# A change to a kernel

A Trainium2 kernel in Tile for eight cores. Each change is traced through the code before it is run; then its result is given, and at the end why.

## The inputs

From the reference program:

~~~python
kernel_name = 'mk_recurrent_d2_jaxref_r4_5bc175'
~~~

The reference program's inputs, by name, type and shape, before any split over the cores:

~~~text
L0_attn_x: bfloat16 [4, 1024, 256]
L0_attn_Wz: bfloat16 [256, 256]
L0_attn_bz: bfloat16 [256]
L0_attn_Wh: bfloat16 [256, 256]
L0_attn_bh: bfloat16 [256]
L0_ffn_gate_weight: bfloat16 [16, 256]
L0_ffn_e_bias: bfloat16 [16]
L0_ffn_gate_proj: bfloat16 [16, 128, 256]
L0_ffn_up_proj: bfloat16 [16, 128, 256]
L0_ffn_down_proj: bfloat16 [16, 256, 128]
L1_attn_theta: bfloat16 [16, 16]
L1_attn_W_c: bfloat16 [256, 256]
L1_attn_b_c: bfloat16 [256]
L1_ffn_router_w: bfloat16 [16, 256]
L1_ffn_correction_bias: bfloat16 [16]
L1_ffn_gate_w: bfloat16 [16, 256, 64]
L1_ffn_up_w: bfloat16 [16, 256, 64]
L1_ffn_down_w: bfloat16 [16, 64, 256]
L1_ffn_shared_gate_w: bfloat16 [512, 256]
L1_ffn_shared_up_w: bfloat16 [512, 256]
L1_ffn_shared_down_w: bfloat16 [256, 512]
~~~

## The kernel

This version passes the check below.

~~~python
from contextlib import ExitStack
import numpy as np
import concourse.bass as bass
from concourse import mybir
from concourse.libnrt import (
    PhysicalAddress,
    get_dma_mask_from_physical,
    logical_to_physical_core_id,
)
from concourse.masks import make_identity
BF = mybir.dt.bfloat16
F32 = mybir.dt.float32
I32 = mybir.dt.int32
ACT = mybir.ActivationFunctionType
OP = mybir.AluOpType
AX = mybir.AxisListType
ENG = mybir.EngineType
MESH = ("core_a", "core_b")
GROUPS = [list(range(8))]
BIG = 3.0e38
TWO_PI = 6.283185307179586
TINY = 1.0e-30
def input_shard_spec():
    return {"L0_attn_x": (MESH, "hbm", None)}
def route(arm, rank):
    node = arm.node_id_4
    lg = arm.logical - arm.logical % 8 + rank
    src = logical_to_physical_core_id(arm.logical % 128, node & 1, trn_type="TRN2")
    dst = logical_to_physical_core_id(lg % 128, node & 1, trn_type="TRN2")
    pa = PhysicalAddress.from_phys(dst, node_id=node)
    return pa, get_dma_mask_from_physical(src, dst)
def kernel(tc, ins, outs):
    nc = tc.nc
    out = outs[0]
    x_d = ins["L0_attn_x"]
    pid = nc.partition_id()
    V, A, G, P, S = nc.vector, nc.scalar, nc.gpsimd, nc.tensor, nc.sync
    masks = np.zeros((8, 9), np.float32)
    for r in range(8):
        masks[r, r - 1 if r % 2 else 8] = 1.0
    mask_d = nc.inline_tensor(masks, name="carry_mask")
    cT_d = nc.dram_tensor("combT_scratch", [3, 16, 256], BF, kind="Internal")
    def flat(name, pat):
        return ins[name][:].rearrange(pat)
    with (
        tc.tile_pool(name="w", bufs=1) as wp,
        tc.tile_pool(name="act", bufs=1) as ap,
        tc.tile_pool(name="rot", bufs=3) as rp,
        tc.tile_pool(name="small", bufs=2) as sp,
        tc.tile_pool(name="ps", bufs=2, space=bass.MemoryType.PSUM) as pp,
        ExitStack() as order,
    ):
        order.enter_context(tc.manual_schedule())
        xt = ap.tile([128, 4, 256], BF, name="xt")
        for hf in range(2):
            A.dma_start(
                out=xt[:, 2 * hf : 2 * hf + 2, :],
                in_=x_d[0, 256 * hf : 256 * hf + 256, :].rearrange("(t p) c -> p t c", p=128),
            )
        ident = wp.tile([128, 128], BF, name="ident")
        make_identity(nc, ident[:])
        nhalf = wp.tile([128, 2], F32, name="nhalf")
        G.memset(nhalf[:], -0.5)
        junk = wp.tile([128, 512], BF, name="junk")
        V.memset(junk[:], 0.0)
        tiny = wp.tile([128, 1], F32, name="tiny")
        V.memset(tiny[:], TINY)
        warm = wp.tile([128, 1], F32, name="warm")
        A.activation(warm[:], tiny[:], ACT.Sigmoid)
        hall = ap.tile([9, 256], F32, name="hall")
        V.memset(hall[:], 2.0)
        gs = wp.tile([128, 4, 8], F32, name="gs")
        V.memset(gs[:], -BIG)
        top2 = wp.tile([128, 4, 4, 8], F32, name="top2")
        V.memset(top2[:], 2.0e38)
        top4 = wp.tile([128, 4, 2, 8], F32, name="top4")
        V.memset(top4[:], 2.0e38)
        def vec2(name):
            t = wp.tile([128, 2], BF, name=name + "_b")
            with nc.allow_non_contiguous_dma(reason="bias columns"):
                G.dma_start(out=t[:], in_=ins[name][:].rearrange("(k p) -> p k", p=128))
            return t
        def row(name, n):
            t = wp.tile([128, n], BF, name=name + "_r")
            G.dma_start(out=t[:], in_=ins[name][:].unsqueeze(0).to_broadcast([128, n]))
            return t
        gwT = wp.tile([128, 2, 16], BF, name="gwT")
        wzT = wp.tile([128, 2, 256], BF, name="wzT")
        whT = wp.tile([128, 2, 256], BF, name="whT")
        gpT = wp.tile([128, 2, 2048], BF, name="gpT")
        upT = wp.tile([128, 2, 2048], BF, name="upT")
        dnT = wp.tile([128, 1, 4096], BF, name="dnT")
        gp_f = flat("L0_ffn_gate_proj", "e i h -> (e i) h")
        up_f = flat("L0_ffn_up_proj", "e i h -> (e i) h")
        dn_f = flat("L0_ffn_down_proj", "e h i -> (e h) i")
        T_ = S.dma_start_transpose
        T_(out=gwT[:], in_=ins["L0_ffn_gate_weight"][:])
        T_(out=wzT[:], in_=ins["L0_attn_Wz"][:])
        T_(out=whT[:], in_=ins["L0_attn_Wh"][:])
        def l0_weights(lo, hi, what):
            s, s2 = slice(lo, hi), slice(2 * lo, 2 * hi)
            if "g" in what:
                T_(out=gpT[:, :, s], in_=gp_f[s, :])
                T_(out=upT[:, :, s], in_=up_f[s, :])
            if "d" in what:
                T_(out=dnT[:, :, s2], in_=dn_f[s2, :])
        l0_weights(0, 512, "g")
        l0_weights(512, 1024, "g")
        l0_weights(1024, 2048, "g")
        l0_weights(0, 1024, "d")
        l0_weights(1024, 2048, "d")
        rwT = wp.tile([128, 2, 16], BF, name="rwT")
        sgT = wp.tile([128, 2, 512], BF, name="sgT")
        suT = wp.tile([128, 2, 512], BF, name="suT")
        sdT = wp.tile([128, 4, 256], BF, name="sdT")
        wcT = wp.tile([128, 2, 256], BF, name="wcT")
        gw1 = wp.tile([128, 2, 16, 64], BF, name="gw1")
        uw1 = wp.tile([128, 2, 16, 64], BF, name="uw1")
        dw1 = wp.tile([128, 8, 256], BF, name="dw1")
        T_(out=rwT[:], in_=ins["L1_ffn_router_w"][:])
        T_(out=sgT[:], in_=ins["L1_ffn_shared_gate_w"][:])
        T_(out=suT[:], in_=ins["L1_ffn_shared_up_w"][:])
        T_(out=sdT[:], in_=ins["L1_ffn_shared_down_w"][:])
        T_(out=wcT[:], in_=ins["L1_attn_W_c"][:])
        eb_r = row("L0_ffn_e_bias", 16)
        bz_b = vec2("L0_attn_bz")
        bh_b = vec2("L0_attn_bh")
        mw = wp.tile([9, 1], F32, name="mw")
        with nc.allow_non_contiguous_dma(reason="mask column"):
            G.dma_start(out=mw[:], in_=mask_d[bass.ds(pid, 1), :].rearrange("o n -> n o"))
        cb_r = row("L1_ffn_correction_bias", 16)
        bc_r = row("L1_attn_b_c", 256)
        sel16 = wp.tile([16, 16, 128], BF, name="sel16")
        V.tensor_copy(sel16[:], ident[0:16, 0:16].unsqueeze(2).to_broadcast([16, 16, 128]))
        sel64 = wp.tile([16, 16, 64], BF, name="sel64")
        def ln_stats(src, tag, mid=None):
            st = sp.tile([128, 2, 6], F32, name="st" + tag, tag="st")
            mv = sp.tile([128, 2, 2], F32, name="mv" + tag, tag="mv")
            for t in range(2):
                V.bn_stats(out=st[:, t, :], in_=src[:, t, :])
            if mid:
                mid()
            for t in range(2):
                V.bn_aggr(out=mv[:, t, :], in_=st[:, t, :])
            rs = sp.tile([128, 2], F32, name="rs" + tag, tag="rs")
            ve = sp.tile([128, 2], F32, name="ve" + tag, tag="ve")
            V.tensor_scalar(out=ve[:], in0=mv[:, :, 1], scalar1=1e-5, scalar2=None, op0=OP.add)
            G.tensor_tensor(out=rs[:], in0=ve[:], in1=nhalf[:], op=OP.pow)
            return mv, rs
        def ln_apply(src, mv, rs, tag, dve_tiles):
            nm = sp.tile([128, 2], F32, name="nmr" + tag, tag="nmr")
            V.scalar_tensor_tensor(out=nm[:], in0=mv[:, :, 0], scalar=-1.0, in1=rs[:], op0=OP.mult, op1=OP.mult)
            xn = sp.tile([128, 2, 256], BF, name="xn" + tag, tag="xn")
            for t in range(2):
                if t in dve_tiles:
                    V.tensor_scalar(
                        out=xn[:, t, :], in0=src[:, t, :], scalar1=mv[:, t, 0:1], scalar2=rs[:, t : t + 1],
                        op0=OP.subtract, op1=OP.mult,
                    )
                else:
                    A.activation(xn[:, t, :], src[:, t, :], ACT.Identity, bias=nm[:, t : t + 1], scale=rs[:, t : t + 1])
            return xn
        def ln_transpose(xn, dst, hf, tag, eng):
            pt = pp.tile([128, 2, 2, 128], BF, name="pt" + tag, tag="m")
            for t in range(2):
                for k in range(2):
                    P.transpose(out=pt[:, k, t, :], in_=xn[:, t, 128 * k : 128 * k + 128], identity=ident[:])
            (V.tensor_copy if eng == "v" else A.copy)(
                dst[:, :, 256 * hf : 256 * hf + 256], pt[:].rearrange("p k t c -> p k (t c)")
            )
        def router_logits(xnT, wT, t0, nt, layer):
            tg = "L%d%d" % (layer, t0)
            lg = pp.tile([128, nt, 16], F32, name="lg" + tg, tag="m")
            for t in range(nt):
                for k in range(2):
                    c0 = 128 * (t0 + t)
                    P.matmul(lg[:, t, :], lhsT=xnT[:, k, c0 : c0 + 128], rhs=wT[:, k, :], start=k == 0, stop=k == 1)
            sl = sp.tile([128, nt, 16], F32, name="sl" + tg, tag="sl")
            if layer == 0:
                A.activation(sl[:], lg[:], ACT.Sigmoid)
            else:
                A.activation(sl[:], lg[:], ACT.Silu, bias=tiny[:])
            return lg, sl
        def router_pick(lg, sl, bias, t0, nt, layer):
            tg = "L%d%d" % (layer, t0)
            def T(shape, nm):
                return sp.tile(shape, F32, name=nm + tg, tag=nm)
            if layer == 0:
                sc = sl
            else:
                sc = T([128, nt, 16], "sc")
                V.tensor_scalar(out=sc[:], in0=lg[:], scalar1=TINY, scalar2=None, op0=OP.add)
                V.reciprocal(out=sc[:], in_=sc[:])
                V.tensor_tensor(out=sc[:], in0=sc[:], in1=sl[:], op=OP.mult)
            sb = T([128, nt, 16], "sb")
            V.tensor_tensor(out=sb[:], in0=sc[:], in1=bias, op=OP.add)
            v = sb[:].rearrange("p t (g a b) -> p (t g) a b", g=4, a=2, b=2)
            hi = T([128, 4 * nt, 2], "hi")
            lo = T([128, 4 * nt, 2], "lo")
            V.tensor_tensor(out=hi[:], in0=v[:, :, :, 0], in1=v[:, :, :, 1], op=OP.max)
            V.tensor_tensor(out=lo[:], in0=v[:, :, :, 0], in1=v[:, :, :, 1], op=OP.min)
            c3 = T([128, 4 * nt, 3], "c3")
            V.tensor_tensor(out=c3[:, :, 0], in0=hi[:, :, 0], in1=hi[:, :, 1], op=OP.add)
            V.tensor_tensor(out=c3[:, :, 1:3], in0=hi[:], in1=lo[:], op=OP.add)
            V.tensor_reduce(
                out=gs[:, 0:nt, 0:4], in_=c3[:].rearrange("p (t g) c -> p t g c", t=nt), axis=AX.X, op=OP.max
            )
            rep = T([128, nt, 8], "rep")
            tmp = T([128, nt, 16], "tmp")
            for t in range(nt):
                V.max(out=top2[:, t, 0, :], in_=gs[:, t, :])
            for t in range(nt):
                V.match_replace(
                    out=rep[:, t, :], in_to_replace=top2[:, t, :, 0:2], in_values=gs[:, t, :], imm_value=BIG
                )
            tv = tmp[:].rearrange("p t (g a) -> p t g a", g=4)
            sv = sb[:].rearrange("p t (g a) -> p t g a", g=4)
            if layer == 0:
                gm = T([128, nt, 4], "gm")
                V.tensor_scalar(out=gm[:], in0=rep[:, :, 0:4], scalar1=1.0e38, scalar2=None, op0=OP.is_ge)
                V.tensor_tensor(out=tv, in0=sv, in1=gm[:].unsqueeze(3).to_broadcast([128, nt, 4, 4]), op=OP.mult)
            else:
                off = T([128, nt, 4], "off")
                V.tensor_scalar(
                    out=off[:], in0=rep[:, :, 0:4], scalar1=1.0e38, scalar2=-1.0e37, op0=OP.is_lt, op1=OP.mult
                )
                V.tensor_tensor(out=tv, in0=sv, in1=off[:].unsqueeze(3).to_broadcast([128, nt, 4, 4]), op=OP.add)
            rep4 = T([128, nt, 16], "rep4")
            for t in range(nt):
                V.max(out=top4[:, t, 0, :], in_=tmp[:, t, :])
            for t in range(nt):
                V.match_replace(
                    out=rep4[:, t, :], in_to_replace=top4[:, t, :, 0:4], in_values=tmp[:, t, :], imm_value=BIG
                )
            cmb = sp.tile([128, nt, 16], BF, name="cmb" + tg, tag="cmb")
            if layer == 0:
                V.scalar_tensor_tensor(out=cmb[:], in0=rep4[:], scalar=1.0e38, in1=sc[:], op0=OP.is_ge, op1=OP.mult)
                return cmb, rep4, sc
            sel = T([128, nt, 16], "sel")
            V.scalar_tensor_tensor(out=sel[:], in0=rep4[:], scalar=1.0e38, in1=sc[:], op0=OP.is_ge, op1=OP.mult)
            den = T([128, nt], "den")
            V.tensor_reduce(out=den[:], in_=sel[:], axis=AX.X, op=OP.add)
            V.tensor_scalar(out=den[:], in0=den[:], scalar1=1e-20, scalar2=None, op0=OP.add)
            V.reciprocal(out=den[:], in_=den[:])
            V.tensor_tensor(out=cmb[:], in0=sel[:], in1=den[:].unsqueeze(2).to_broadcast([128, nt, 16]), op=OP.mult)
            return cmb
        def router_send(cmb, t0, nt, layer, tag):
            tg = "L%d%d" % (layer, t0)
            n = nt * 128
            ctp = pp.tile([16, nt, 128], BF, name="ctp" + tg, tag=tag)
            for t in range(nt):
                P.transpose(out=ctp[:, t, :], in_=cmb[:, t, :], identity=ident[:])
            ct = sp.tile([16, n], BF, name="ct" + tg, tag="ct")
            A.copy(ct[:], ctp[:].rearrange("e t c -> e (t c)"))
            if layer == 0:
                cb = rp.tile([128, 16, 256], BF, name="cb01", tag="cb0", bufs=2)
                S.dma_start(out=cT_d[2], in_=ct[:, 256:512])
                for i in range(2):
                    e = slice(8 * i, 8 * i + 8)
                    S.dma_start(out=cb[:, e, :], in_=cT_d[2, e, :].unsqueeze(0).to_broadcast([128, 8, 256]))
                return ct, cb
            if t0:
                return ct
            S.dma_start(out=cT_d[t0 // 2], in_=ct[:])
            cb = rp.tile([128, 8, 256], BF, name="cb1" + tg, tag="cb1", bufs=2)
            pr = cT_d[t0 // 2].rearrange("(j two) c -> two j c", two=2)
            for i in range(2):
                S.dma_start(out=cb[64 * i : 64 * i + 64], in_=pr[i].unsqueeze(0).to_broadcast([64, 8, 256]))
            return cb
        cbA = rp.tile([128, 16, 256], BF, name="cb00", tag="cb0", bufs=2)
        def cb_spread(j):
            pb = pp.tile([128, 2, 256], F32, name="pb", tag="m")
            for e in range(2):
                P.matmul(pb[:, e, :], lhsT=sel16[:, 2 * j + e, :], rhs=ct0[:, 0:256], start=True, stop=True)
            A.copy(cbA[:, 2 * j : 2 * j + 2, :], pb[:])
        def spread_combine(j):
            pb = pp.tile([128, 2, 256], F32, name="pb1", tag="m")
            for e in range(2):
                q = 2 * j + e
                P.matmul(
                    pb[:, e, :], lhsT=sel64[:, 2 * q : 2 * q + 2, :].rearrange("p a b -> p (a b)"), rhs=ct1[:],
                    start=True, stop=True,
                )
            hw = hws[1, 1, j]
            V.tensor_tensor(out=hw[:], in0=hw[:], in1=pb[:], op=OP.mult)
        xnT = ap.tile([128, 2, 512], BF, name="xnT")
        x1 = ap.tile([128, 4, 256], F32, name="x1")
        xn1T = ap.tile([128, 2, 512], BF, name="xn1T")
        cb1 = [None, None]
        ys = {}
        hws = {}
        gus = {}
        def gate_up(L, hf, j):
            gate_mm(L, hf, j)
            gate_act(L, hf, j)
        def gate_mm(L, hf, j):
            hs = slice(256 * hf, 256 * hf + 256)
            gu = pp.tile([128, 2, 2, 256], F32, name="gu%d" % L, tag="gu")
            for d, ws in ((0, (gpT, gw1, sgT)), (1, (upT, uw1, suT))):
                for e in range(2):
                    for k in range(2):
                        if L == 0:
                            c0 = 128 * (2 * j + e)
                            lhsT = ws[0][:, k, c0 : c0 + 128]
                        elif j < 4:
                            e0 = 4 * j + 2 * e
                            lhsT = ws[1][:, k, e0 : e0 + 2, :].rearrange("p e h -> p (e h)")
                        else:
                            c0 = 256 * (j - 4) + 128 * e
                            lhsT = ws[2][:, k, c0 : c0 + 128]
                        P.matmul(
                            gu[:, d, e, :], lhsT=lhsT, rhs=(xnT if L == 0 else xn1T)[:, k, hs], start=k == 0, stop=k == 1
                        )
            gus[L, hf, j] = gu
        def gate_act(L, hf, j):
            gu = gus[L, hf, j]
            sg = rp.tile([128, 2, 256], BF, name="sg", tag="sg")
            A.activation(sg[:], gu[:, 0], ACT.Silu)
            hw = rp.tile([128, 2, 256], BF, name="hw", tag="hw", bufs=12)
            V.tensor_tensor(out=hw[:], in0=sg[:], in1=gu[:, 1], op=OP.mult)
            hws[L, hf, j] = hw
        def combine(L, hf, j, eng):
            hw = hws[L, hf, j]
            cb = (cb0 if L == 0 else cb1)[hf]
            eng.tensor_tensor(out=hw[:], in0=hw[:], in1=cb[:, 2 * j : 2 * j + 2, :], op=OP.mult)
        def down(L, hf, j, first=False, last=False):
            if first:
                ys[L, hf] = pp.tile([128, 2, 256], F32, name="y%d_%d" % (L, hf), tag="y")
            y, hw = ys[L, hf], hws[L, hf, j]
            for e in range(2):
                if L == 0:
                    rhs = dnT[:, 0, 256 * (2 * j + e) : 256 * (2 * j + e) + 256]
                else:
                    rhs = dw1[:, 2 * j + e, :] if j < 4 else sdT[:, 2 * (j - 4) + e, :]
                for t in range(2):
                    P.matmul(
                        y[:, t, :], lhsT=hw[:, e, 128 * t : 128 * t + 128], rhs=rhs,
                        start=first and e == 0 and t == 0, stop=last and e == 1 and t == 1, skip_group_check=True,
                    )
        def cdown(L, hf, j, first=False, last=False, eng=None):
            combine(L, hf, j, eng or G)
            down(L, hf, j, first, last)
        xh = [xt[:, 0:2, :], xt[:, 2:4, :]]
        wu = pp.tile([128, 2, 512], F32, name="wu", tag="gu")
        def keep_warm(dst, n):
            for _ in range(n):
                P.matmul(dst, lhsT=ident[:], rhs=junk[:], start=True, stop=True)
        keep_warm(wu[:, 0, :], 14)
        stA = ln_stats(xh[0], "a0")
        xns = []
        stB = ln_stats(xh[1], "a1", mid=lambda: xns.append(ln_apply(xh[0], *stA, "a0", (0,))))
        ln_transpose(xns[0], xnT, 0, "a0", "v")
        gate_mm(0, 0, 0)
        ln_transpose(ln_apply(xh[1], *stB, "a1", (0,)), xnT, 1, "a1", "v")
        th_b = wp.tile([128, 2], BF, name="th_b")
        with nc.allow_non_contiguous_dma(reason="theta columns"):
            G.dma_start(
                out=th_b[:],
                in_=ins["L1_attn_theta"][:].rearrange("h d -> (h d)").rearrange("(k p) -> p k", p=128),
            )
        ebf = wp.tile([128, 4, 16], F32, name="ebf")
        hbz = wp.tile([128, 2], F32, name="hbz")
        hbh = wp.tile([128, 2], F32, name="hbh")
        bh2 = wp.tile([128, 2], F32, name="bh2")
        t1 = ap.tile([128, 2, 512], F32, name="t1")
        wh2 = wp.tile([128, 2, 256], BF, name="wh2")
        G.tensor_copy(ebf[:], eb_r[:].unsqueeze(1).to_broadcast([128, 4, 16]))
        G.tensor_scalar(out=hbz[:], in0=bz_b[:], scalar1=0.5, scalar2=None, op0=OP.mult)
        G.tensor_scalar(out=hbh[:], in0=bh_b[:], scalar1=0.5, scalar2=None, op0=OP.mult)
        G.tensor_scalar(out=bh2[:], in0=bh_b[:], scalar1=2.0, scalar2=1.0, op0=OP.mult, op1=OP.add)
        V.tensor_scalar(out=wh2[:], in0=whT[:], scalar1=2.0, scalar2=None, op0=OP.mult)
        lg0, sl0 = router_logits(xnT, gwT, 0, 4, 0)
        tt = ap.tile([128, 2, 512], F32, name="tt")
        ts = ap.tile([128, 2, 512], F32, name="ts")
        aa = ap.tile([128, 2, 512], F32, name="aa")
        bb = ap.tile([128, 2, 512], F32, name="bb")
        hh = ap.tile([128, 2, 512], F32, name="hh")
        pres = []
        for hk in range(2):
            cs = slice(128 * hk, 128 * hk + 128)
            kz = pp.tile([128, 512], F32, name="kz%d" % hk, tag="y")
            for k in range(2):
                P.matmul(kz[:], lhsT=wzT[:, k, cs], rhs=xnT[:, k, :], start=k == 0, stop=k == 1)
            pre = pp.tile([128, 512], F32, name="pre%d" % hk, tag="m")
            for k in range(2):
                P.matmul(pre[:], lhsT=wh2[:, k, cs], rhs=xnT[:, k, :], start=k == 0, stop=k == 1)
            A.activation(tt[:, hk, :], kz[:], ACT.Tanh, bias=hbz[:, hk : hk + 1], scale=0.5)
            A.activation(ts[:, hk, :], pre[:], ACT.Tanh, bias=hbh[:, hk : hk + 1], scale=0.25)
            pres.append(pre)
            G.tensor_scalar(out=aa[:, hk, :], in0=tt[:, hk, :], scalar1=-0.5, scalar2=0.5, op0=OP.mult, op1=OP.add)
            G.tensor_scalar(out=t1[:, hk, :], in0=tt[:, hk, :], scalar1=1.0, scalar2=1.0, op0=OP.mult, op1=OP.add)
            G.tensor_scalar(out=ts[:, hk, :], in0=ts[:, hk, :], scalar1=1.0, scalar2=1.0, op0=OP.mult, op1=OP.add)
        A.activation(warm[:], tiny[:], ACT.Silu)
        cmb0, sel0, sc0 = router_pick(lg0, sl0, ebf[:], 0, 4, 0)
        def gru_bits(hk):
            V.scalar_tensor_tensor(
                out=ts[:, hk, :], in0=pres[hk][:], scalar=bh2[:, hk : hk + 1], in1=ts[:, hk, :], op0=OP.add, op1=OP.max
            )
            G.tensor_tensor(out=bb[:, hk, :], in0=ts[:, hk, :], in1=t1[:, hk, :], op=OP.mult)
        def gru_scan(hk, dst, init):
            V.tensor_tensor_scan(out=dst[:, hk, :], data0=aa[:, hk, :], data1=bb[:, hk, :], initial=init, op0=OP.mult, op1=OP.add)
        def l1_weights():
            for t, n in ((gw1, "L1_ffn_gate_w"), (uw1, "L1_ffn_up_w")):
                for k in range(2):
                    S.dma_start(out=t[:, k], in_=ins[n][:, 128 * k : 128 * k + 128, :].rearrange("e p h -> p e h"))
            S.dma_start(out=dw1[:], in_=flat("L1_ffn_down_w", "e h c -> (e h) c").rearrange("(j p) c -> p j c", p=128))
        identf = wp.tile([128, 128], F32, name="identf")
        G.tensor_copy(identf[:], ident[:])
        G.tensor_copy(sel64[:], ident[0:16, 0:16].unsqueeze(2).to_broadcast([16, 16, 64]))
        cbf = wp.tile([128, 2, 16], F32, name="cbf")
        G.tensor_copy(cbf[:], cb_r[:].unsqueeze(1).to_broadcast([128, 2, 16]))
        def half_angle(src, shape, nm):
            ni = rp.tile(shape, I32, name="ni" + nm, tag="ni%d" % len(shape), bufs=2)
            V.tensor_scalar(out=ni[:], in0=src, scalar1=1.0 / TWO_PI, scalar2=None, op0=OP.mult)
            rr = rp.tile(shape, F32, name="rr" + nm, tag="rr%d" % len(shape), bufs=2)
            V.scalar_tensor_tensor(out=rr[:], in0=ni[:], scalar=-TWO_PI, in1=src, op0=OP.mult, op1=OP.add)
            return rr
        def sin_sq(rr):
            A.activation(rr[:], rr[:], ACT.Sin, scale=0.5)
            A.activation(rr[:], rr[:], ACT.Square)
        ctn = ap.tile([128, 2], F32, name="ctn")
        ctp_ = ap.tile([128, 2], F32, name="ctp_")
        pT = ap.tile([128, 2, 512], BF, name="pT")
        def cos_theta():
            rr = half_angle(th_b[:], [128, 2], "th")
            sin_sq(rr)
            V.tensor_scalar(out=ctp_[:], in0=rr[:], scalar1=-2.0, scalar2=1.0, op0=OP.mult, op1=OP.add)
            V.tensor_scalar(out=ctn[:], in0=ctp_[:], scalar1=-2.0, scalar2=None, op0=OP.mult)
        def project(rr, hf):
            sin_sq(rr)
            for k in range(2):
                A.activation(
                    pT[:, k, 256 * hf : 256 * hf + 256], rr[:, k, :], ACT.Identity,
                    scale=ctn[:, k : k + 1], bias=ctp_[:, k : k + 1],
                )
        hb = ap.tile([128, 2, 512], BF, name="hb")
        hts = [None, None]
        def h_tokens(hf):
            hT = pp.tile([128, 2, 256], BF, name="hT%d" % hf, tag="m")
            for t in range(2):
                for hk in range(2):
                    c0 = 256 * hf + 128 * t
                    P.transpose(out=hT[:, t, 128 * hk : 128 * hk + 128], in_=hb[:, hk, c0 : c0 + 128], identity=ident[:])
            hts[hf] = rp.tile([128, 2, 256], BF, name="hts", tag="hts", bufs=2)
            A.mul(hts[hf][:], hT[:], 0.25)
        def residual0(hf):
            g0 = rp.tile([128, 2, 256], BF, name="gate0", tag="gate0", bufs=2)
            for t in range(2):
                A.activation(g0[:, t, :], ys[0, hf][:, t, :], ACT.Silu, scale=rden[:, 2 * hf + t : 2 * hf + t + 1])
            x1h = x1[:, 2 * hf : 2 * hf + 2, :]
            V.tensor_tensor(out=g0[:], in0=g0[:], in1=hts[hf][:], op=OP.mult)
            V.tensor_tensor(out=x1h, in0=g0[:], in1=xh[hf], op=OP.add)
            return x1h
        hend = ap.tile([128, 2], F32, name="hend")
        hrow = ap.tile([1, 256], F32, name="hrow")
        init = ap.tile([128, 2], F32, name="init")
        pO = ap.tile([128, 2, 512], BF, name="pO")
        vO = ap.tile([128, 4, 256], BF, name="vO")
        xg = ap.tile([128, 7, 4, 256], BF, name="xg")
        rden = ap.tile([128, 4], F32, name="rden")
        gru_bits(0)
        gru_bits(1)
        gate_act(0, 0, 0)
        gate_mm(0, 0, 1)
        ct0, cbB = router_send(cmb0, 0, 4, 0, "y")
        gate_act(0, 0, 1)
        wu2 = pp.tile([128, 512], F32, name="wu2", tag="y")
        keep_warm(wu2[:], 4)
        cb0 = [cbA, cbB]
        l1_weights()
        cb_spread(0)
        keep_warm(wu2[:], 3)
        gru_scan(0, hh, 2.0)
        gate_up(0, 0, 2)
        cb_spread(1)
        cb_spread(2)
        keep_warm(wu2[:], 1)
        cb_spread(3)
        gru_scan(1, hh, 2.0)
        V.tensor_copy(hend[:], hh[:, :, 511])
        gate_up(0, 0, 3)
        hrow_p = pp.tile([1, 2, 128], F32, name="hrow_p", tag="m")
        for hk in range(2):
            P.matmul(hrow_p[:, hk, :], lhsT=hend[:, hk : hk + 1], rhs=identf[:], start=True, stop=True)
        A.copy(hrow[:], hrow_p[:].rearrange("o k c -> o (k c)"))
        cb_spread(4)
        cb_spread(5)
        cdown(0, 0, 0, first=True)
        V.scalar_tensor_tensor(out=sel0[:], in0=sel0[:], scalar=1.0e38, in1=sc0[:], op0=OP.is_ge, op1=OP.mult)
        gate_up(0, 0, 4)
        V.tensor_reduce(out=rden[:], in_=sel0[:], axis=AX.X, op=OP.add)
        combine(0, 0, 1, G)
        combine(0, 0, 2, G)
        cos_theta()
        bc_h = wp.tile([128, 2, 256], BF, name="bc_h")
        V.tensor_copy(bc_h[:, 0, :], bc_r[:])
        V.tensor_scalar(out=bc_h[:, 1, :], in0=bc_r[:], scalar1=0.5, scalar2=None, op0=OP.mult)
        with tc.collective(replica_groups=GROUPS, shared_outs=[hall[0:8, :]], sems=1) as cc:
            (recv,) = cc.sems
            inc = cc.remote_dma_broadcast_einops(hall[0:8, :], hrow[:], remote_sem=recv, repeat="R p f -> S (R p) f")
            cc.wait_inc(recv, inc, acquire=[hall[0:8, :]])
        order.close()
        order.enter_context(tc.manual_schedule(engines={ENG.PE, ENG.SP, ENG.Activation}))
        cb_spread(6)
        cb_spread(7)
        down(0, 0, 1)
        gate_up(0, 0, 5)
        V.tensor_scalar(out=rden[:], in0=rden[:], scalar1=1e-20, scalar2=None, op0=OP.add)
        down(0, 0, 2)
        gate_up(0, 0, 6)
        V.reciprocal(out=rden[:], in_=rden[:])
        cdown(0, 0, 3, eng=V)
        gate_up(0, 0, 7)
        cdown(0, 0, 4)
        gate_up(0, 1, 0)
        cdown(0, 0, 5)
        gate_up(0, 1, 1)
        init_p = pp.tile([128, 2], F32, name="init_p", tag="m")
        for hk in range(2):
            P.matmul(init_p[:, hk : hk + 1], lhsT=hall[:, 128 * hk : 128 * hk + 128], rhs=mw[:], start=True, stop=True)
        V.tensor_copy(init[:], init_p[:])
        V.tensor_copy(pO[:, 0, 0:1], init[:, 0:1])
        V.tensor_copy(vO[:, 0, 0:1], init[:, 0:1])
        gru_scan(0, hb, init[:, 0:1])
        gru_scan(1, hb, init[:, 1:2])
        cdown(0, 0, 6, eng=V)
        cdown(0, 0, 7, last=True)
        gate_up(0, 1, 2)
        gate_up(0, 1, 3)
        h_tokens(0)
        x1A = residual0(0)
        st = ln_stats(x1A, "b0")
        cdown(0, 1, 0, first=True)
        gate_up(0, 1, 4)
        cdown(0, 1, 1)
        xn = ln_apply(x1A, *st, "b0", (0,))
        gate_up(0, 1, 5)
        cdown(0, 1, 2, eng=V)
        h_tokens(1)
        gate_up(0, 1, 6)
        cdown(0, 1, 3)
        cdown(0, 1, 4)
        gate_up(0, 1, 7)
        ln_transpose(xn, xn1T, 0, "b0", "a")
        cdown(0, 1, 5, eng=V)
        lgA, slA = router_logits(xn1T, rwT, 0, 2, 1)
        cdown(0, 1, 6)
        order.close()
        order.enter_context(tc.manual_schedule(engines={ENG.PE, ENG.SP}))
        g1 = ap.tile([128, 4, 256], F32, name="g1")
        bx = ap.tile([128, 4, 256], F32, name="bx")
        def gate1(hf):
            s = slice(2 * hf, 2 * hf + 2)
            y = ys[1, hf][:]
            if hf == 0:
                A.activation(g1[:, s, :], y, ACT.Silu)
            else:
                A.activation(g1[:, s, :], y, ACT.Tanh, scale=0.5)
                V.scalar_tensor_tensor(out=g1[:, s, :], in0=g1[:, s, :], scalar=1.0, in1=y, op0=OP.add, op1=OP.mult)
            G.tensor_tensor(
                out=bx[:, s, :], in0=g1[:, s, :], in1=bc_h[:, hf, :].unsqueeze(1).to_broadcast([128, 2, 256]), op=OP.mult
            )
            G.tensor_tensor(out=bx[:, s, :], in0=bx[:, s, :], in1=x1[:, s, :], op=OP.add)
        vv = ap.tile([128, 4, 256], BF, name="vv")
        def values(kp):
            vp = pp.tile([128, 2, 256], F32, name="vp", tag="m")
            for t in range(2):
                c0 = 256 * kp + 128 * t
                for k in range(2):
                    P.matmul(vp[:, t, :], lhsT=pT[:, k, c0 : c0 + 128], rhs=wcT[:, k, :], start=k == 0, stop=k == 1)
            A.copy(vv[:, 2 * kp : 2 * kp + 2, :], vp[:])
        gate_up(1, 0, 4)
        cdown(0, 1, 7, last=True)
        x1B = residual0(1)
        st = ln_stats(x1B, "b1")
        xn = ln_apply(x1B, *st, "b1", (0,))
        gate_up(1, 0, 5)
        gate_up(1, 0, 0)
        down(1, 0, 4, first=True)
        gate_up(1, 0, 1)
        down(1, 0, 5)
        ln_transpose(xn, xn1T, 1, "b1", "v")
        rrA = half_angle(xn1T[:, :, 0:256], [128, 2, 256], "xA")
        cmbA = router_pick(lgA, slA, cbf[:], 0, 2, 1)
        gate_up(1, 0, 2)
        project(rrA, 0)
        gate_up(1, 0, 3)
        lgB, slB = router_logits(xn1T, rwT, 2, 2, 1)
        gate_up(1, 1, 4)
        cb1[0] = router_send(cmbA, 0, 2, 1, "m")
        values(0)
        rrB = half_angle(xn1T[:, :, 256:512], [128, 2, 256], "xB")
        project(rrB, 1)
        gate_up(1, 1, 5)
        cmbB = router_pick(lgB, slB, cbf[:], 2, 2, 1)
        gate_up(1, 1, 0)
        for j in range(4):
            combine(1, 0, j, V)
        down(1, 1, 4, first=True)
        gate_up(1, 1, 1)
        down(1, 1, 5)
        gate_up(1, 1, 2)
        ct1 = router_send(cmbB, 2, 2, 1, "m")
        order.close()
        order.enter_context(tc.manual_schedule(engines={ENG.PE, ENG.SP, ENG.Activation}))
        values(1)
        with tc.collective(replica_groups=GROUPS, shared_outs=[pO[:], vO[:]], sems=2, alternate_barrier_sems=True) as cc:
            for arm in tc.SwitchCoreId([ENG.Pool], n=256):
                pa, mask = route(arm, (arm.logical % 8) ^ 1)
                cc.remote_dma(
                    pO[:], pT[:], remote_sem=cc.sems[0], pid=pa.pnc, routing_id=pa.rid, dma_engine_mask=mask
                )
                cc.remote_dma(
                    vO[:], vv[:], remote_sem=cc.sems[1], pid=pa.pnc, routing_id=pa.rid, dma_engine_mask=mask
                )
                cc.wait_inc(cc.sems[0], bin(mask).count("1"), acquire=[pO[:]])
                cc.wait_inc(cc.sems[1], bin(mask).count("1"), acquire=[vO[:]])
        gate_up(1, 1, 3)
        spread_combine(0)
        spread_combine(1)
        for j in range(4):
            down(1, 0, j, last=j == 3)
        gate1(0)
        A.activation(warm[:], tiny[:], ACT.Exp)
        xo = ap.tile([128, 4, 256], BF, name="xo")
        def scores(qt):
            qs = slice(128 * qt, 128 * qt + 128)
            ss = pp.tile([128, 2, 512], F32, name="ss", tag="gu")
            for i, src in enumerate((pT, pO)):
                for k in range(2):
                    P.matmul(ss[:, i, :], lhsT=pT[:, k, qs], rhs=src[:, k, :], start=k == 0, stop=k == 1)
            mx = sp.tile([128, 1], F32, name="mx", tag="mx")
            V.tensor_reduce(out=mx[:], in_=ss[:].rearrange("p a c -> p (a c)"), axis=AX.X, op=OP.max)
            nm = sp.tile([128, 1], F32, name="nm", tag="nm")
            A.mul(nm[:], mx[:], -0.25)
            pe = rp.tile([128, 8, 128], BF, name="pe", tag="pe", bufs=2)
            sm = sp.tile([128, 1], F32, name="sm", tag="sm")
            A.activation(
                pe[:].rearrange("p a c -> p (a c)"), ss[:].rearrange("p a c -> p (a c)"), ACT.Exp,
                bias=nm[:], scale=0.25, accum_out=sm[:],
            )
            return pe, sm
        def flip(qt, pe, sm):
            pt = pp.tile([128, 8, 128], BF, name="ptp", tag="m")
            for kt in range(8):
                P.transpose(out=pt[:, kt, :], in_=pe[:, kt, :], identity=ident[:])
            pts = rp.tile([128, 8, 128], BF, name="pts", tag="pts", bufs=2)
            V.tensor_copy(pts[:, 0:4, :], pt[:, 0:4, :])
            A.copy(pts[:, 4:8, :], pt[:, 4:8, :])
            ri = sp.tile([128, 1], F32, name="ri", tag="ri")
            if qt >= 2:
                V.tensor_scalar(out=sm[:], in0=sm[:], scalar1=2.0, scalar2=None, op0=OP.mult)
            V.reciprocal(out=ri[:], in_=sm[:])
            return pts, ri
        def weigh(qt, pts, ri):
            o = pp.tile([128, 256], F32, name="o", tag="y")
            for kt in range(8):
                P.matmul(o[:], lhsT=pts[:, kt, :], rhs=(vv if kt < 4 else vO)[:, kt % 4, :], start=kt == 0, stop=kt == 7)
            on = rp.tile([128, 256], F32, name="on", tag="on", bufs=2)
            V.scalar_tensor_tensor(out=on[:], in0=o[:], scalar=ri[:], in1=g1[:, qt, :], op0=OP.mult, op1=OP.mult)
            V.tensor_tensor(out=xo[:, qt, :], in0=on[:], in1=bx[:, qt, :], op=OP.add)
        V.tensor_copy(xg[:, 0, 0, 0:1], pO[:, 0, 0:1])
        with tc.collective(replica_groups=GROUPS, shared_outs=[xg[:]], sems=4, alternate_barrier_sems=True) as cc:
            spread_combine(2)
            sc = [scores(0)]
            spread_combine(3)
            sc.append(scores(1))
            for j in range(4):
                down(1, 1, j, last=j == 3)
            gate1(1)
            fl = flip(0, *sc[0])
            for qt in range(4):
                if qt + 2 < 4:
                    sc.append(scores(qt + 2))
                nxt = flip(qt + 1, *sc[qt + 1]) if qt < 3 else None
                weigh(qt, *fl)
                fl = nxt
            of = out[:].rearrange("b s c -> (b s) c").rearrange("(r q p) c -> p r q c", r=8, q=4, p=128)
            for arm in tc.SwitchCoreId([ENG.Pool, ENG.SP], n=256):
                rank = arm.logical % 8
                if rank == 0:
                    cc.wait_entry_barrier(synchronizes=[xg[:]])
                    total = 0
                    base = arm.logical
                    for r in range(1, 8):
                        node = arm.node_id_4
                        src = logical_to_physical_core_id((base + r) % 128, node & 1, trn_type="TRN2")
                        dst = logical_to_physical_core_id(base % 128, node & 1, trn_type="TRN2")
                        total += bin(get_dma_mask_from_physical(src, dst)).count("1")
                    for qt in range(4):
                        cc.wait_inc(cc.sems[qt], total, acquire=[xg[:, :, qt, :]])
                        S.dma_start(out=of[:, 0, qt], in_=xo[:, qt, :])
                        S.dma_start(out=of[:, 1:8, qt], in_=xg[:, :, qt, :])
                else:
                    pa, mask = route(arm, 0)
                    for qt in range(4):
                        cc.remote_dma(
                            xg[:, rank - 1, qt, :], xo[:, qt, :], remote_sem=cc.sems[qt],
                            pid=pa.pnc, routing_id=pa.rid, dma_engine_mask=mask,
                        )
~~~

## The check

Each version is built for the chip and then run in the instruction-level simulator with its race detector on. The run must end, and the outputs must be finite and agree with the reference within bounds. A version can fail by a data race, a semaphore race, a deadlock, NaN or inf, wrong values, a read of memory that it has not written, or a refusal by the build. The simulator fills memory that was never written with NaN and refuses most reads of bytes that still belong to an earlier tile. Tile gives a tile its slot at its first write; tiles of one tag take their slots in the order in which the code first writes them, while other ready work may be reordered; a deadlock over slots is found when the kernel is built.

## Change 1, to the kernel above

~~~diff
--- before.py
+++ after.py
@@ -549,18 +549,20 @@
         order.enter_context(tc.manual_schedule(engines={ENG.PE, ENG.SP}))
         g1 = ap.tile([128, 4, 256], F32, name="g1")
         bx = ap.tile([128, 4, 256], F32, name="bx")
-        def gate1(hf):
+        def gate1_bias(hf):
             s = slice(2 * hf, 2 * hf + 2)
-            y = ys[1, hf][:]
-            if hf == 0:
-                A.activation(g1[:, s, :], y, ACT.Silu)
-            else:
-                A.activation(g1[:, s, :], y, ACT.Tanh, scale=0.5)
-                V.scalar_tensor_tensor(out=g1[:, s, :], in0=g1[:, s, :], scalar=1.0, in1=y, op0=OP.add, op1=OP.mult)
             G.tensor_tensor(
                 out=bx[:, s, :], in0=g1[:, s, :], in1=bc_h[:, hf, :].unsqueeze(1).to_broadcast([128, 2, 256]), op=OP.mult
             )
             G.tensor_tensor(out=bx[:, s, :], in0=bx[:, s, :], in1=x1[:, s, :], op=OP.add)
+        def gate1_act():
+            A.activation(g1[:, 2:4, :], ys[1, 1][:], ACT.Tanh, scale=0.5)
+        def gate1_rest():
+            s = slice(2, 4)
+            V.scalar_tensor_tensor(
+                out=g1[:, s, :], in0=g1[:, s, :], scalar=1.0, in1=ys[1, 1][:], op0=OP.add, op1=OP.mult
+            )
+            gate1_bias(1)
         vv = ap.tile([128, 4, 256], BF, name="vv")
         def values(kp):
             vp = pp.tile([128, 2, 256], F32, name="vp", tag="m")
@@ -620,7 +622,8 @@
         spread_combine(1)
         for j in range(4):
             down(1, 0, j, last=j == 3)
-        gate1(0)
+        A.activation(g1[:, 0:2, :], ys[1, 0][:], ACT.Silu)
+        gate1_bias(0)
         A.activation(warm[:], tiny[:], ACT.Exp)
         xo = ap.tile([128, 4, 256], BF, name="xo")
         def scores(qt):
@@ -634,7 +637,7 @@
             nm = sp.tile([128, 1], F32, name="nm", tag="nm")
             A.mul(nm[:], mx[:], -0.25)
             pe = rp.tile([128, 8, 128], BF, name="pe", tag="pe", bufs=2)
-            sm = sp.tile([128, 1], F32, name="sm", tag="sm")
+            sm = sp.tile([128, 1], F32, name="sm", tag="sm", bufs=4)
             A.activation(
                 pe[:].rearrange("p a c -> p (a c)"), ss[:].rearrange("p a c -> p (a c)"), ACT.Exp,
                 bias=nm[:], scale=0.25, accum_out=sm[:],
@@ -644,10 +647,10 @@
             pt = pp.tile([128, 8, 128], BF, name="ptp", tag="m")
             for kt in range(8):
                 P.transpose(out=pt[:, kt, :], in_=pe[:, kt, :], identity=ident[:])
-            pts = rp.tile([128, 8, 128], BF, name="pts", tag="pts", bufs=2)
+            pts = rp.tile([128, 8, 128], BF, name="pts", tag="pts", bufs=3)
             V.tensor_copy(pts[:, 0:4, :], pt[:, 0:4, :])
             A.copy(pts[:, 4:8, :], pt[:, 4:8, :])
-            ri = sp.tile([128, 1], F32, name="ri", tag="ri")
+            ri = sp.tile([128, 1], F32, name="ri", tag="ri", bufs=4)
             if qt >= 2:
                 V.tensor_scalar(out=sm[:], in0=sm[:], scalar1=2.0, scalar2=None, op0=OP.mult)
             V.reciprocal(out=ri[:], in_=sm[:])
@@ -656,25 +659,36 @@
             o = pp.tile([128, 256], F32, name="o", tag="y")
             for kt in range(8):
                 P.matmul(o[:], lhsT=pts[:, kt, :], rhs=(vv if kt < 4 else vO)[:, kt % 4, :], start=kt == 0, stop=kt == 7)
+            return o
+        def finish_tile(qt, o, fl):
+            ri = fl[1]
             on = rp.tile([128, 256], F32, name="on", tag="on", bufs=2)
             V.scalar_tensor_tensor(out=on[:], in0=o[:], scalar=ri[:], in1=g1[:, qt, :], op0=OP.mult, op1=OP.mult)
             V.tensor_tensor(out=xo[:, qt, :], in0=on[:], in1=bx[:, qt, :], op=OP.add)
         V.tensor_copy(xg[:, 0, 0, 0:1], pO[:, 0, 0:1])
+        order.close()
+        order.enter_context(tc.manual_schedule(engines={ENG.PE, ENG.SP, ENG.Activation, ENG.DVE}))
         with tc.collective(replica_groups=GROUPS, shared_outs=[xg[:]], sems=4, alternate_barrier_sems=True) as cc:
             spread_combine(2)
-            sc = [scores(0)]
             spread_combine(3)
-            sc.append(scores(1))
+            s0 = scores(0)
+            s1 = scores(1)
             for j in range(4):
                 down(1, 1, j, last=j == 3)
-            gate1(1)
-            fl = flip(0, *sc[0])
-            for qt in range(4):
-                if qt + 2 < 4:
-                    sc.append(scores(qt + 2))
-                nxt = flip(qt + 1, *sc[qt + 1]) if qt < 3 else None
-                weigh(qt, *fl)
-                fl = nxt
+            f0 = flip(0, *s0)
+            gate1_act()
+            s2 = scores(2)
+            f1 = flip(1, *s1)
+            s3 = scores(3)
+            gate1_rest()
+            w0 = weigh(0, *f0)
+            f2 = flip(2, *s2)
+            finish_tile(0, w0, f0)
+            w1 = weigh(1, *f1)
+            f3 = flip(3, *s3)
+            finish_tile(1, w1, f1)
+            finish_tile(2, weigh(2, *f2), f2)
+            finish_tile(3, weigh(3, *f3), f3)
             of = out[:].rearrange("b s c -> (b s) c").rearrange("(r q p) c -> p r q c", r=8, q=4, p=128)
             for arm in tc.SwitchCoreId([ENG.Pool, ENG.SP], n=256):
                 rank = arm.logical % 8
~~~

### Trace

**Step 1. Inventory of the hunks.**
- a: `gate1` becomes `gate1_bias(hf)` (Pool ops on `bx`), `gate1_act()` (ScalarE Tanh from `ys[1, 1]` into `g1[:, 2:4]`) and `gate1_rest()` (VectorE product, then `gate1_bias(1)`).
- b: `gate1(0)` becomes an inline Silu into `g1[:, 0:2]` plus `gate1_bias(0)`.
- c: tag `sm` goes from 2 slots to 4.
- d: `pts` goes from 2 to 3, `ri` from 2 to 4.
- e: `weigh` returns PSUM tile `o` (tag `y`); `finish_tile` does the two VectorE ops.
- f: the schedule is closed and reopened with PE, SP, Activation and DVE fixed. Both spreads now precede both scores, and the tail is unrolled by hand.

**Step 2. Hunks a and b: are the values the same?**
For half 0, Silu of `ys[1, 0][:]` lands in `g1[:, 0:2, :]`, and `gate1_bias(0)` reads that slice with `bc_h[:, 0]`. For half 1, Tanh with `scale=0.5` fills `g1[:, 2:4, :]`, then `op0=OP.add` with 1.0 and `op1=OP.mult` by `ys[1, 1][:]` gives twice silu. The half copy `bc_h[:, 1, :]` and the doubled `sm` for `qt >= 2` compensate as before. The pieces run in the order act, rest, bias, and Tile tracks each read of `g1`.
Operands: VectorE reads one PSUM tensor (`ys[1, 1]`) and one SBUF tensor. Pool reads only `g1`, `bc_h`, `bx` and `x1`, all in SBUF. These are legal.

**Step 3. Hunk e: do the names and indices agree?**
`flip` returns `pts, ri`, so `f0[0]` is `pts` and `f0[1]` is `ri`; `weigh(0, *f0)` binds both. `ri = fl[1]` picks the reciprocal. Tile by tile: 0 uses `w0, f0`; 1 uses `w1, f1`; 2 and 3 evaluate `weigh` as an argument before `finish_tile` is entered. Flips receive `s0` to `s3` with matching indices. All four `xo[:, qt, :]` are written before the `SwitchCoreId` code that sends or stores them. `bx` for tiles 2 and 3 comes from `gate1_rest()`, before their finish. No name is used before it is bound.

**Step 4. Hunks c and d: space.**
Growth is one `pts` slot of 8·128·2 = 2048 bytes, and two slots each of `sm` and `ri`, about 128 bytes if padded to 32. Added per partition with 32-byte rounding: pool `w` 58368, `act` 71840, `rot` 64640 (with `pts` at 6144), `small` about 9088. The total is 203936, against about 208 KiB = 212992 in the Trainium skill's SBUF page. About 9 KB remains, so it fits.

**Step 5. Hunk f: orders on the fixed engines.**
- PE: pb2, pb3, ss0, ss1, down(1,1,0..3), T0, ss2, T1, ss3, w0, T2, w1, T3, w2, w3.
- ScalarE: nm0, exp0, nm1, exp1, copy0, Tanh, nm2, exp2, copy1, nm3, exp3, copy2, copy3.
- VectorE: mul2, mul3, mx0, mx1, copy0, ri0, mx2, copy1, ri1, mx3, gate product, copy2, sm2, ri2, finish0, copy3, sm3, ri3, finish1, finish2, finish3.

These orders must be consistent with every slot release.

**Step 6. Does tag `gu` (2 slots) cycle?**
ss0 and ss1 replace the tiles of `gate_up(1, 1, 2)` and `gate_up(1, 1, 3)`, whose readers (Silu and the product) precede in code. ss2 needs mx0 and exp0, neither of which depends on T0. ss3 needs mx1 and exp1. All release before use.

**Step 7. Tag `m` (2 slots).**
pb2 follows the `values(1)` tile, pb0 and pb1, so it needs the multiply of spread 0; pb3 needs that of spread 1. Those multiplies were traced before the fixed DVE section and wait only on work traced before it. T0 needs mul2, T1 needs mul3. T2 needs both copies of ptp0: VectorE copy0 and ScalarE copy0, behind nothing later than T0. T3 needs both copies of ptp1, ahead of mx3 and exp3. Closed.

**Step 8. Tag `y` (2 slots): can w0 or w1 wait on a VectorE op that waits on it?**
Before it, `ys[1, 0]` and `ys[1, 1]` are live. w0 takes the slot that Silu on `ys[1, 0]` freed. w1 needs Tanh and the gate product, and the product stands on VectorE ahead of copy2, needing only Tanh. w2 needs finish0, which waits w0 and copy2's place in the queue; copy2 waits T2, which PE issues right after w0. w3 needs finish1, which stands behind copy3; copy3 waits T3, ahead of w2 on PE. No cycle.

**Step 9. SBUF rings.**
`pe` has 2 slots: exp2 needs T0, exp3 needs T1, and both transposes precede on PE. `pts` has 3: copy3 needs w0, which is before T3. `on` has 2: finish2 needs finish0's add. `sm` and `ri` have four slots for four tiles, so finish0 reads an `ri` that nothing reuses. `mx` and `nm`: the third use needs nm0 and exp0, both early. `hw` tiles are unchanged.

**Step 10. Do the first multiplies hold back the down loop?**
`down(1, 1, j)` for j = 0..3 needs multiplies 0 to 3. mul2 and mul3 head the VectorE list, and mx0 comes after them. PE issues pb2 and pb3 before ss0, so moving spread 3 up needs only `hws[1, 1, 3]`, which `gate_up(1, 1, 3)` made earlier. The accumulation into `ys[1, 1]` still starts at `down(1, 1, 4, first=True)` and ends at j = 3, ahead of Tanh.

**Step 11. Could VectorE's new fixed order stall the exchange between cores?**
`V.tensor_copy(xg[:, 0, 0, 0:1], pO[:, 0, 0:1])` waits for the peer's `pO`. The peer sends `pT` and `vv`, completed earlier by ScalarE work that does not pass through this section. The copy stands outside the new section. The sends into `xg` keep their semaphores, totals and barrier; only the time at which `xo` is ready changes. Reads of `pO` and `vO` by scores and weigh still follow `acquire`.

**Step 12. PSUM bank sharing.**
VectorE and ScalarE both read one `ptp` bank, and VectorE and ScalarE both read `ss`. The Trainium skill's PSUM page makes simultaneous access an error; these are tracked accesses to one tile, which Tile serialises. Tanh and the product on `ys[1, 1]` are joined by `g1` as well.

**Step 13. Weighing.**
The riskiest new access is w1's write into the slot of `ys[1, 1]` with VectorE order now fixed; `gate1_rest()` standing before `w0 = weigh(0, *f0)` closes it. What remains unseen is how the builder treats reopening the schedule with `ENG.DVE`, a form whose sibling calls appear throughout. The forecast is that this version passes.

Verdict before the run: it passes the check (chance of passing: 88 in 100).

### Result

The version passed the check.

## Why change 1 passed

A near version deadlocked:

~~~text
concourse.bass_interp.DeadlockException: Deadlock detected!
Tile ri_2309 (needed by I-2311, InstReciprocal from kernel.py::656) is waiting for a slot of tag 'ri' (without tag= or offset=, a tile's tag is its name) of pool 'small' (bufs=2); all of that tag's slots are held by ri_2244, ri_2271.
Tile o_2342 (needed by I-2343, InstMatmult from kernel.py::661) is waiting for a slot of tag 'y' of pool 'ps' (bufs=2); all of that tag's slots are held by o_2288, o_2315.
If the tiles on a line above must be live at the same time, raise bufs= for their tag or give some of them another tag.
[cut]
~~~

From that version to this one:

~~~diff
--- before.py
+++ after.py
@@ -638,5 +638,5 @@
             A.mul(nm[:], mx[:], -0.25)
             pe = rp.tile([128, 8, 128], BF, name="pe", tag="pe", bufs=2)
-            sm = sp.tile([128, 1], F32, name="sm", tag="sm")
+            sm = sp.tile([128, 1], F32, name="sm", tag="sm", bufs=4)
             A.activation(
                 pe[:].rearrange("p a c -> p (a c)"), ss[:].rearrange("p a c -> p (a c)"), ACT.Exp,
@@ -648,8 +648,8 @@
             for kt in range(8):
                 P.transpose(out=pt[:, kt, :], in_=pe[:, kt, :], identity=ident[:])
-            pts = rp.tile([128, 8, 128], BF, name="pts", tag="pts", bufs=2)
+            pts = rp.tile([128, 8, 128], BF, name="pts", tag="pts", bufs=3)
             V.tensor_copy(pts[:, 0:4, :], pt[:, 0:4, :])
             A.copy(pts[:, 4:8, :], pt[:, 4:8, :])
-            ri = sp.tile([128, 1], F32, name="ri", tag="ri")
+            ri = sp.tile([128, 1], F32, name="ri", tag="ri", bufs=4)
             if qt >= 2:
                 V.tensor_scalar(out=sm[:], in0=sm[:], scalar1=2.0, scalar2=None, op0=OP.mult)
~~~

The riskiest place is the third reciprocal on VectorE, whose order the change fixes with `ENG.DVE`. In code order `f2 = flip(2, *s2)` comes before `finish_tile(0, w0, f0)`, so `V.reciprocal(out=ri[:], in_=sm[:])` for tile 2 is issued ahead of the `scalar_tensor_tensor` that last reads the `ri` of tile 0. With `tag="ri", bufs=4` each of the four reciprocals has a slot of its own, so none of them waits for a slot of `ri`.

The near version left the tag on the pool's two slots. Its message says `ri_2309` waits while `ri_2244` and `ri_2271` hold both. These are tiles 2, 0 and 1 in creation order. Tile 0's slot is freed only by `finish_tile(0, ...)`, which stands behind the waiting reciprocal on the same fixed queue: a cycle. `o_2342`, the third `o`, waits behind it, since `o_2288` is also released by that finish.

In the same hunk the third `pts` slot is likely not needed against this deadlock (not run): `weigh(0, ...)` precedes flip 2 on PE and `weigh(1, ...)` precedes flip 3.

The earlier kernel kept two `ri` slots safely: VectorE's order was not fixed there, and `weigh(0, ...)` contained the finish and stood before `flip(2, ...)`. The rule, that on a fixed queue a slot's release must not stand behind its next claimant, comes from the message and the code.

On a chip. No chip run of this version is shown, and a pass in the simulator leaves that open.

The trace in hindsight. Step 9 decided it: "`sm` and `ri` have four slots for four tiles, so finish0 reads an `ri` that nothing reuses". It rests on step 5's VectorE list, which recounts correctly, with ri2 ahead of finish0. Step 8 follows the `o` wait the message also names. Step 4's 203936 bytes and the margin of about 9 KB recount. Step 13 names the w1 write as the riskiest access; the near run shows the tighter place was ri2 before finish0, which step 9 had closed. Step 13's open doubt, how the builder treats `ENG.DVE` in the reopened schedule, was left to unseen builder behaviour; the pass settles that this build accepts it.

To carry over. When a change fixes an engine's order and moves a tile's last reader behind a later write of the same tag on that engine, count how many tiles of the tag are live at that write and compare with `bufs`.
